# Routing-table order on the vector, tensor and sync engines, and one store semaphore per early group in the first feed-forward layer

A Trainium2 kernel in raw Bass, reviewed for correctness before it was run.

## The reference

~~~python
import numpy as np
import jax
import jax.numpy as jnp
def _softmax(x, axis=-1):
    return jax.nn.softmax(x, axis=axis)
def _gelu(x):
    return jax.nn.gelu(x, approximate=True)
def _silu(x):
    return jax.nn.silu(x)
def _sigmoid(x):
    return jax.nn.sigmoid(x)
def _layernorm(x, axis=-1, eps=1e-05):
    m = jnp.mean(x, axis=axis, keepdims=True)
    v = jnp.var(x, axis=axis, keepdims=True)
    return (x - m) / jnp.sqrt(v + eps)
def _scatter_add(tgt, idx, src, axis=0):
    return tgt.at[idx].add(src)
def _segment_sum(src, seg, n):
    return jax.ops.segment_sum(src, seg, n)
kernel_name = 'mk_cond_seq_d4_seqx_r4_28f910'
def setup_inputs(seed: int=0):
    np.random.seed(seed)
    _w = jnp.asarray
    def _rec_inputs():
        import jax
        import jax.numpy as jnp
        _rk = jax.random.key(seed)
        x = -1.528e-05 + 0.9999 * jax.random.normal(jax.random.fold_in(_rk, 1), (64, 64, 512), jnp.float32)
        _lenS = 64 - jax.random.randint(jax.random.fold_in(_rk, 7), (64,), 0, max(1, 64 // 4) + 1, jnp.int32)
        _lenS2 = 64 - jax.random.randint(jax.random.fold_in(_rk, 8), (64,), 0, max(1, 64 // 4) + 1, jnp.int32)
        itok_B_1_2 = jax.random.randint(jax.random.fold_in(_rk, 11), (64,), 1, 3, jnp.int32)
        itok_B_17_1546 = jax.random.randint(jax.random.fold_in(_rk, 13), (64,), 17, 1547, jnp.int32)
        return (x, itok_B_1_2, itok_B_17_1546, _lenS)
    x, itok_B_1_2, itok_B_17_1546, _lenS = _rec_inputs()
    def _L0_cond_setup():
        import jax, jax.numpy as jnp
        import numpy as np
        H = 512
        K = 256
        R = 3
        B = 8
        S = 512
        LN_EPS = 1e-05
        key = jax.random.key(seed)
        ks = jax.random.split(key, 8)
        sd_d = 1.0 / np.sqrt(H)
        sd_u = 1.0 / np.sqrt(K)
        return {'role': jax.random.randint(ks[0], (B,), 0, R), 'hidden_states': jax.random.normal(ks[1], (B, S, H), dtype=jnp.float32), 'W_down': jax.random.uniform(ks[2], (R, H, K), jnp.float32, -sd_d, sd_d), 'b_down': jax.random.uniform(ks[3], (R, K), jnp.float32, -sd_d, sd_d), 'W_up': jax.random.uniform(ks[4], (R, K, H), jnp.float32, -sd_u, sd_u), 'b_up': jax.random.uniform(ks[5], (R, H), jnp.float32, -sd_u, sd_u), 'gamma': jnp.ones((R, H), jnp.float32), 'beta': jnp.zeros((R, H), jnp.float32)}
    _L0_cond_all = _L0_cond_setup()
    _L0_cond_in = {k: v for k, v in _L0_cond_all.items() if k in ('W_down', 'b_down', 'W_up', 'b_up', 'gamma', 'beta')}
    del _L0_cond_all
    def _L1_cond_setup():
        import jax, jax.numpy as jnp
        import numpy as np
        B, T, V = (8, 128, 512)
        H = 4 * V
        key = jax.random.key(seed)
        ks = jax.random.split(key, 16)
        s = lambda n: 1.0 / np.sqrt(n)
        inp = {'x': jax.random.uniform(ks[0], (B, T, V), dtype=jnp.float32), 'lens': jax.random.randint(ks[1], (B,), 1, T, dtype=jnp.int64), 'target_codes': jax.random.randint(ks[2], (B,), 0, V, dtype=jnp.int64), 'Wq': jax.random.normal(ks[3], (V, V), jnp.float32) * s(V), 'Wk': jax.random.normal(ks[4], (V, V), jnp.float32) * s(V), 'Wv': jax.random.normal(ks[5], (V, V), jnp.float32) * s(V), 'Wp': jax.random.normal(ks[6], (V, V), jnp.float32) * s(V), 'bp': jnp.zeros((V,), jnp.float32), 'cW1': jax.random.normal(ks[7], (V, H), jnp.float32) * s(V), 'cb1': jnp.zeros((H,), jnp.float32), 'cW2': jax.random.normal(ks[8], (H, V), jnp.float32) * s(H), 'cb2': jnp.zeros((V,), jnp.float32), 'mW1': jax.random.normal(ks[9], (2 * V, H), jnp.float32) * s(2 * V), 'mb1': jnp.zeros((H,), jnp.float32), 'mW2': jax.random.normal(ks[10], (H, V), jnp.float32) * s(H), 'mb2': jnp.zeros((V,), jnp.float32)}
        return inp
    _L1_cond_all = _L1_cond_setup()
    _L1_cond_in = {k: v for k, v in _L1_cond_all.items() if k in ('Wq', 'Wk', 'Wv', 'Wp', 'bp', 'cW1', 'cb1', 'cW2', 'cb2', 'mW1', 'mb1', 'mW2', 'mb2')}
    del _L1_cond_all
    def _L2_cond_setup():
        import jax, jax.numpy as jnp
        import numpy as np
        H = 512
        K = 256
        R = 3
        B = 8
        S = 512
        LN_EPS = 1e-05
        key = jax.random.key(seed)
        ks = jax.random.split(key, 8)
        sd_d = 1.0 / np.sqrt(H)
        sd_u = 1.0 / np.sqrt(K)
        return {'role': jax.random.randint(ks[0], (B,), 0, R), 'hidden_states': jax.random.normal(ks[1], (B, S, H), dtype=jnp.float32), 'W_down': jax.random.uniform(ks[2], (R, H, K), jnp.float32, -sd_d, sd_d), 'b_down': jax.random.uniform(ks[3], (R, K), jnp.float32, -sd_d, sd_d), 'W_up': jax.random.uniform(ks[4], (R, K, H), jnp.float32, -sd_u, sd_u), 'b_up': jax.random.uniform(ks[5], (R, H), jnp.float32, -sd_u, sd_u), 'gamma': jnp.ones((R, H), jnp.float32), 'beta': jnp.zeros((R, H), jnp.float32)}
    _L2_cond_all = _L2_cond_setup()
    _L2_cond_in = {k: v for k, v in _L2_cond_all.items() if k in ('W_down', 'b_down', 'W_up', 'b_up', 'gamma', 'beta')}
    del _L2_cond_all
    def _L3_cond_setup():
        import jax, jax.numpy as jnp
        import numpy as np
        B, S, H = (8, 512, 512)
        BN = 256
        E = 3
        LN_EPS = 1e-05
        key = jax.random.key(seed)
        ks = jax.random.split(key, 8)
        stream = jax.random.randint(ks[0], (B,), 0, E, dtype=jnp.int32)
        hidden_states = jax.random.normal(ks[1], (B, S, H), dtype=jnp.float32)
        W_down = jax.random.normal(ks[2], (E, H, BN), dtype=jnp.float32) * 0.02
        b_down = jnp.zeros((E, BN), dtype=jnp.float32)
        W_up = jax.random.normal(ks[3], (E, BN, H), dtype=jnp.float32) * 0.02
        b_up = jnp.zeros((E, H), dtype=jnp.float32)
        ln_w = jnp.ones((E, H), dtype=jnp.float32)
        ln_b = jnp.zeros((E, H), dtype=jnp.float32)
        return {'stream': stream, 'hidden_states': hidden_states, 'W_down': W_down, 'b_down': b_down, 'W_up': W_up, 'b_up': b_up, 'ln_w': ln_w, 'ln_b': ln_b}
    _L3_cond_all = _L3_cond_setup()
    _L3_cond_in = {k: v for k, v in _L3_cond_all.items() if k in ('W_down', 'b_down', 'W_up', 'b_up', 'ln_w', 'ln_b')}
    del _L3_cond_all
    return {'x': x, 'itok_B_1_2': itok_B_1_2, 'itok_B_17_1546': itok_B_17_1546, '_lenS': _lenS, 'L0_cond_W_down': _L0_cond_in['W_down'], 'L0_cond_b_down': _L0_cond_in['b_down'], 'L0_cond_W_up': _L0_cond_in['W_up'], 'L0_cond_b_up': _L0_cond_in['b_up'], 'L0_cond_gamma': _L0_cond_in['gamma'], 'L0_cond_beta': _L0_cond_in['beta'], 'L1_cond_Wq': _L1_cond_in['Wq'], 'L1_cond_Wk': _L1_cond_in['Wk'], 'L1_cond_Wv': _L1_cond_in['Wv'], 'L1_cond_Wp': _L1_cond_in['Wp'], 'L1_cond_bp': _L1_cond_in['bp'], 'L1_cond_cW1': _L1_cond_in['cW1'], 'L1_cond_cb1': _L1_cond_in['cb1'], 'L1_cond_cW2': _L1_cond_in['cW2'], 'L1_cond_cb2': _L1_cond_in['cb2'], 'L1_cond_mW1': _L1_cond_in['mW1'], 'L1_cond_mb1': _L1_cond_in['mb1'], 'L1_cond_mW2': _L1_cond_in['mW2'], 'L1_cond_mb2': _L1_cond_in['mb2'], 'L2_cond_W_down': _L2_cond_in['W_down'], 'L2_cond_b_down': _L2_cond_in['b_down'], 'L2_cond_W_up': _L2_cond_in['W_up'], 'L2_cond_b_up': _L2_cond_in['b_up'], 'L2_cond_gamma': _L2_cond_in['gamma'], 'L2_cond_beta': _L2_cond_in['beta'], 'L3_cond_W_down': _L3_cond_in['W_down'], 'L3_cond_b_down': _L3_cond_in['b_down'], 'L3_cond_W_up': _L3_cond_in['W_up'], 'L3_cond_b_up': _L3_cond_in['b_up'], 'L3_cond_ln_w': _L3_cond_in['ln_w'], 'L3_cond_ln_b': _L3_cond_in['ln_b']}
def reference(x, itok_B_1_2, itok_B_17_1546, _lenS, L0_cond_W_down, L0_cond_b_down, L0_cond_W_up, L0_cond_b_up, L0_cond_gamma, L0_cond_beta, L1_cond_Wq, L1_cond_Wk, L1_cond_Wv, L1_cond_Wp, L1_cond_bp, L1_cond_cW1, L1_cond_cb1, L1_cond_cW2, L1_cond_cb2, L1_cond_mW1, L1_cond_mb1, L1_cond_mW2, L1_cond_mb2, L2_cond_W_down, L2_cond_b_down, L2_cond_W_up, L2_cond_b_up, L2_cond_gamma, L2_cond_beta, L3_cond_W_down, L3_cond_b_down, L3_cond_W_up, L3_cond_b_up, L3_cond_ln_w, L3_cond_ln_b):
    import jax
    import jax.numpy as jnp
    def _L0_cond_ref(role, hidden_states, W_down, b_down, W_up, b_up, gamma, beta):
        import jax, jax.numpy as jnp
        import numpy as np
        H = 512
        K = 256
        R = 3
        B = 8
        S = 512
        LN_EPS = 1e-05
        h = jnp.einsum('bsh,bhk->bsk', hidden_states, W_down[role]) + b_down[role][:, None, :]
        h = jax.nn.gelu(h, approximate=False)
        u = jnp.einsum('bsk,bkh->bsh', h, W_up[role]) + b_up[role][:, None, :]
        y = hidden_states + u
        mean = jnp.mean(y, axis=-1, keepdims=True)
        var = jnp.mean(jnp.square(y - mean), axis=-1, keepdims=True)
        yn = (y - mean) * jax.lax.rsqrt(var + LN_EPS)
        return yn * gamma[role][:, None, :] + beta[role][:, None, :]
    def _L1_cond_ref(x, lens, target_codes, Wq, Wk, Wv, Wp, bp, cW1, cb1, cW2, cb2, mW1, mb1, mW2, mb2):
        import jax, jax.numpy as jnp
        import numpy as np
        B, T, V = (8, 128, 512)
        H = 4 * V
        scale = V ** (-0.5)
        q = x @ Wq
        k = x @ Wk
        v = x @ Wv
        attn = jnp.einsum('btd,bTd->btT', q, k) * scale
        attn = jax.nn.softmax(attn, axis=-1)
        attn_out = jnp.einsum('btT,bTd->btd', attn, v) @ Wp + bp
        target_embed = jax.nn.one_hot(target_codes, V, dtype=x.dtype)[:, None, :]
        cms_out = jax.nn.gelu(attn_out @ cW1 + cb1, approximate=False) @ cW2 + cb2
        cms_out = cms_out + target_embed
        concat = jnp.concatenate([attn_out, cms_out], axis=-1)
        modifier = jax.nn.gelu(concat @ mW1 + mb1, approximate=False) @ mW2 + mb2
        out = jnp.clip(x + cms_out + modifier, 0.0, 1.0)
        return out
    def _L2_cond_ref(role, hidden_states, W_down, b_down, W_up, b_up, gamma, beta):
        import jax, jax.numpy as jnp
        import numpy as np
        H = 512
        K = 256
        R = 3
        B = 8
        S = 512
        LN_EPS = 1e-05
        h = jnp.einsum('bsh,bhk->bsk', hidden_states, W_down[role]) + b_down[role][:, None, :]
        h = jax.nn.gelu(h, approximate=False)
        u = jnp.einsum('bsk,bkh->bsh', h, W_up[role]) + b_up[role][:, None, :]
        y = hidden_states + u
        mean = jnp.mean(y, axis=-1, keepdims=True)
        var = jnp.mean(jnp.square(y - mean), axis=-1, keepdims=True)
        yn = (y - mean) * jax.lax.rsqrt(var + LN_EPS)
        return yn * gamma[role][:, None, :] + beta[role][:, None, :]
    def _L3_cond_ref(stream, hidden_states, W_down, b_down, W_up, b_up, ln_w, ln_b):
        import jax, jax.numpy as jnp
        import numpy as np
        B, S, H = (8, 512, 512)
        BN = 256
        E = 3
        LN_EPS = 1e-05
        Wd = W_down[stream]
        bd = b_down[stream]
        Wu = W_up[stream]
        bu = b_up[stream]
        g = ln_w[stream]
        b = ln_b[stream]
        residual = hidden_states
        h = jnp.einsum('bsh,bhk->bsk', hidden_states, Wd) + bd[:, None, :]
        h = jax.nn.gelu(h, approximate=False)
        h = jnp.einsum('bsk,bkh->bsh', h, Wu) + bu[:, None, :]
        h = residual + h
        mean = jnp.mean(h, axis=-1, keepdims=True)
        var = jnp.mean(jnp.square(h - mean), axis=-1, keepdims=True)
        h = (h - mean) * jax.lax.rsqrt(var + LN_EPS)
        return h * g[:, None, :] + b[:, None, :]
    x = _L0_cond_ref(itok_B_1_2, x, L0_cond_W_down, L0_cond_b_down, L0_cond_W_up, L0_cond_b_up, L0_cond_gamma, L0_cond_beta)
    x = _L1_cond_ref(x, _lenS, itok_B_17_1546, L1_cond_Wq, L1_cond_Wk, L1_cond_Wv, L1_cond_Wp, L1_cond_bp, L1_cond_cW1, L1_cond_cb1, L1_cond_cW2, L1_cond_cb2, L1_cond_mW1, L1_cond_mb1, L1_cond_mW2, L1_cond_mb2)
    x = _L2_cond_ref(itok_B_1_2, x, L2_cond_W_down, L2_cond_b_down, L2_cond_W_up, L2_cond_b_up, L2_cond_gamma, L2_cond_beta)
    x = _L3_cond_ref(itok_B_1_2, x, L3_cond_W_down, L3_cond_b_down, L3_cond_W_up, L3_cond_b_up, L3_cond_ln_w, L3_cond_ln_b)
    return x
_drawn_inputs = setup_inputs
def setup_inputs(seed=0):
    import zlib
    import numpy as np
    out = dict(_drawn_inputs(seed))
    spreads = {'L0_cond_gamma': (1.0, 0.2),
     'L0_cond_beta': (0.0, 0.1),
     'L1_cond_bp': (0.0, 0.1),
     'L1_cond_cb1': (0.0, 0.1),
     'L1_cond_cb2': (0.0, 0.1),
     'L1_cond_mb1': (0.0, 0.1),
     'L1_cond_mb2': (0.0, 0.1),
     'L2_cond_gamma': (1.0, 0.2),
     'L2_cond_beta': (0.0, 0.1),
     'L3_cond_b_down': (0.0, 0.452),
     'L3_cond_b_up': (0.0, 0.1),
     'L3_cond_ln_w': (1.0, 0.2),
     'L3_cond_ln_b': (0.0, 0.1)}
    factors = {'L0_cond_b_down': 4.112, 'L2_cond_b_down': 3.162}
    for name, (base, spread) in spreads.items():
        noise = np.random.default_rng([zlib.crc32(name.encode()), seed]).standard_normal(out[name].shape)
        drawn = base * np.exp(spread * noise) if base else spread * noise
        out[name] = jnp.asarray(drawn.astype(out[name].dtype))
    for name, factor in factors.items():
        out[name] = (out[name] * factor).astype(out[name].dtype)
    return out
~~~

## The kernel before

This version passed the check below.

Parts that the change does not touch are left out, as marked.

~~~python
from contextlib import ExitStack
import concourse.bass as bass
from concourse import mybir
F32 = mybir.dt.float32
F32R = mybir.dt.float32r
I32 = mybir.dt.int32
ALU = mybir.AluOpType
ACT = mybir.ActivationFunctionType
AX = mybir.AxisListType.X
P = 128
NSEQ = 64
LEN = 64
D = 512
KD = D // P
BN = 256
KB = BN // P
ROLES = 3
HID = 4 * D
CH = HID // D
GS = 8
NG = NSEQ // GS + ROLES - 1
SLOTS = NG * GS
GT = GS * LEN // P
SROWS = LEN // GT
NROWS = NSEQ * SROWS
SB = 4
SBT = NSEQ * LEN // SB
TT = SBT // P
NH = SBT // 512
HT = TT // NH
XP = 4
XT = TT // XP
SEQ_SB = NSEQ // SB
LN_EPS = 1e-5
SCALE = float(D) ** -0.5
WROW = KD * BN + KB * D + KB
# ... lines 37 to 41 left out
        last = pe.matmul(out, ll, rh, start=False, stop=(i == len(terms) - 1))
    return last
class Tiles:
    def __init__(self, nc, base):
        self.nc, self.place, self.where = nc, base, {}
    def at(self, name, shape, offset, dt=F32):
        self.where[name] = offset
        return self.nc.alloc_sbuf_tensor_at(name, shape, dt, offset=offset)
    def new(self, name, shape, dt=F32):
        size = 4
        for n in shape[1:]:
            size *= n
        unit = 512 if size >= 2048 else 32
        offset = (self.place + unit - 1) // unit * unit
        self.place = offset + size
        return self.at(name, shape, offset, dt)
class Route:
    ROLES_OUT = 6
    SLOT_OUT = 21
    ROLE_ROW = 27
    FIRST_ROWS = 30
    RANK_OUT = 37
    CODES_OUT = 39
    TABLES = 45
    ALL = 49
    def __init__(self, nc, ctx, consts, roles, codes, cb2, at, bank):
        self.consts, self.roles, self.codes, self.cb2 = consts, roles, codes, cb2
        tiles = Tiles(nc, at)
        self.role_i = tiles.new("role_i", [NSEQ, 1], I32)
        self.role_f = tiles.new("role_f", [NSEQ, 1])
        self.role_c = tiles.new("role_c", [NSEQ, 1])
        self.iota3 = tiles.new("iota3", [NSEQ, ROLES])
        self.onehot = tiles.new("onehot", [NSEQ, ROLES])
        self.before = tiles.new("before", [NSEQ, NSEQ])
        self.ones = tiles.new("ones", [NSEQ, NSEQ])
        self.up_i = tiles.new("up_i", [NSEQ, ROLES], I32)
        self.up_r = tiles.new("up_r", [NSEQ, ROLES], I32)
        self.base = tiles.new("base", [NSEQ, ROLES])
        self.packed = tiles.new("packed", [NSEQ, ROLES])
# ... lines 81 to 92 left out
        self.at8 = tiles.new("at8", [NSEQ, GS])
        self.at_rows = tiles.new("at_rows", [NSEQ, GS, SROWS])
        self.iota_grp = tiles.new("iota_grp", [NSEQ, NG])
        self.at_group = tiles.new("at_group", [NSEQ, NG])
# ... lines 97 to 105 left out
        self.at_rank = tiles.new("at_rank", [NSEQ, NSEQ])
        self.codes_i = tiles.new("codes_i", [NSEQ, 1], I32)
        self.codes_f = tiles.new("codes_f", [NSEQ, 1])
        self.codes_b = tiles.new("codes_b", [NSEQ, P])
        self.feat = tiles.new("feat", [P, KD])
# ... lines 111 to 113 left out
        def sem(name):
            return ctx.enter_context(nc.semaphore(f"r_{name}"))
        self.role_in = sem("role_in")
        self.codes_in = sem("codes_in")
        self.cb2_in = sem("cb2_in")
        self.made = sem("made")
# ... lines 120 to 136 left out
        pool.iota(self.feat[:], pattern=[[P, KD]], base=0, channel_multiplier=1, **exact).then_inc(made, 1)
        pool.iota(self.slot_rows[:], pattern=[[P, NG]], base=NROWS, channel_multiplier=1, **exact).then_inc(made, 1)
        pool.wait_ge(made, 10)
        pool.affine_select(out=self.before[:], in_=self.before[:], compare_op=ALU.is_gt, fill=0.0,
                           base=0, pattern=[[1, NSEQ]], channel_multiplier=-1).then_inc(made, 1)
        pool.affine_select(out=ident[:], in_=ident[:], compare_op=ALU.not_equal, fill=1.0,
                           base=0, pattern=[[-1, P]], channel_multiplier=1).then_inc(made, 1)
    def dve_tables(self, v, src_row):
        tab_src, tab_dst, tab_row, target_bias, _ = self.consts
        steps = [0]
        def step(ins):
            ins.then_inc(self.dve, 1)
            steps[0] += 1
            v.wait_ge(self.dve, steps[0])
        step(v.memset(self.base[:], 0.0))
        step(v.memset(self.packed[:], 0.0))
        v.wait_ge(self.made, 12)
        v.wait_ge(self.codes_in, 16)
        step(v.tensor_copy(self.codes_f[:], self.codes_i[:]))
        v.wait_ge(self.role_in, 16)
        step(v.tensor_copy(self.role_f[:], self.role_i[:]))
        step(v.tensor_scalar(self.role_c[:], self.role_f[:], 0.0, float(ROLES - 1), ALU.max, ALU.min))
        step(v.tensor_scalar(self.onehot[:], self.iota3[:], self.role_c[:], None, ALU.is_equal))
        assert steps[0] == self.ROLES_OUT
        v.wait_ge(self.ranks, 1)
        within, count = self.ps_rank[0:NSEQ, 0:ROLES], self.ps_rank[0:NSEQ, ROLES:2 * ROLES]
        step(v.tensor_scalar(self.up_i[:], count, float(GS - 1), None, ALU.add))
        step(v.tensor_scalar(self.up_r[:], self.up_i[:], -GS, None, ALU.bitwise_and))
        step(v.tensor_copy(self.base[:, 1:2], self.up_r[:, 0:1]))
        step(v.tensor_tensor(self.base[:, 2:3], self.base[:, 1:2], self.up_r[:, 1:2], ALU.add))
        step(v.tensor_tensor(self.place[:], self.base[:], within, ALU.add))
        step(v.tensor_tensor(self.placed[:], self.place[:], self.onehot[:], ALU.mult))
        step(v.reduce_sum(self.slot[:], self.placed[:], axis=AX))
        step(v.tensor_copy(self.slot_i[:], self.slot[:]))
        step(v.tensor_scalar(self.in_group_i[:], self.slot_i[:], GS - 1, None, ALU.bitwise_and))
        step(v.tensor_copy(self.in_group[:], self.in_group_i[:]))
        step(v.tensor_tensor(self.group[:], self.slot[:], self.in_group[:], ALU.subtract))
        step(v.tensor_tensor(self.value[:], self.seq_off[:], self.slot[:], ALU.subtract))
        step(v.tensor_scalar(self.at8[:], self.iota8[:], self.in_group[:], None, ALU.is_equal))
        step(v.tensor_copy(self.at_rows[:], self.at8[:].rearrange("b (s a) -> b s a", a=1).broadcast_to([NSEQ, GS, SROWS])))
        step(v.tensor_scalar(self.at_group[:], self.iota_grp[:], self.group[:], self.value[:], ALU.is_equal, ALU.mult))
        assert steps[0] == self.SLOT_OUT
        step(v.tensor_scalar(self.past1[:], self.iota_grp[0:1, :], self.base[0:1, 1:2], None, ALU.is_ge))
        step(v.tensor_scalar(self.past2[:], self.iota_grp[0:1, :], self.base[0:1, 2:3], None, ALU.is_ge))
        step(v.tensor_tensor(self.role_at[:], self.past1[:], self.past2[:], ALU.add))
        for layer in range(3):
            step(v.tensor_scalar(tab_row[:, layer * NG:(layer + 1) * NG], self.role_at[:],
                                 float(ROLES * layer), None, ALU.add))
        assert steps[0] == self.ROLE_ROW
        v.wait_ge(self.slots, 1)
        step(v.scalar_tensor_tensor(out=self.rows[:], in0=self.ps_slot[:, 0:NG], scalar=float(SROWS),
                                    in1=self.slot_rows[:], op0=ALU.mult, op1=ALU.add))
        for j in range(2):
            step(v.tensor_scalar(src_row[j][:], self.rows[:, j:j + 1], float(NROWS - 1), None, ALU.min))
        assert steps[0] == self.FIRST_ROWS
        step(v.tensor_copy(self.packed[:, 1:2], count[:, 0:1]))
        step(v.tensor_tensor(self.packed[:, 2:3], self.packed[:, 1:2], count[:, 1:2], ALU.add))
        step(v.tensor_tensor(self.place[:], self.packed[:], within, ALU.add))
        step(v.tensor_tensor(self.placed[:], self.place[:], self.onehot[:], ALU.mult))
        step(v.reduce_sum(self.rank[:], self.placed[:], axis=AX))
        step(v.scalar_tensor_tensor(out=self.rank_off[:], in0=self.rank[:], scalar=-float(NSEQ), in1=self.slot[:],
                                    op0=ALU.add, op1=ALU.subtract))
        step(v.tensor_scalar(self.rank_at_group[:], self.iota_grp[:], self.group[:], self.rank_off[:],
                             ALU.is_equal, ALU.mult))
        assert steps[0] == self.RANK_OUT
        step(v.tensor_scalar(self.at_rank[:], self.iota_seq[:], self.rank[:], None, ALU.is_equal))
        step(v.tensor_copy(self.codes_b[:], self.codes_f[:].broadcast_to([NSEQ, P])))
        assert steps[0] == self.CODES_OUT
        step(v.tensor_scalar(tab_src[:, 0:NG], self.rows[:], float(NROWS - 1), None, ALU.min))
        step(v.tensor_copy(tab_dst[:, NG:2 * NG], self.rows[:]))
        v.wait_ge(self.rank_slots, 1)
        step(v.scalar_tensor_tensor(out=self.rank_rows[:], in0=self.ps_rank_slot[:, 0:NG], scalar=float(SROWS),
                                    in1=self.slot_rows[:], op0=ALU.mult, op1=ALU.add))
        step(v.tensor_copy(tab_dst[:, 0:NG], self.rank_rows[:]))
        step(v.scalar_tensor_tensor(out=self.live_rows[:], in0=self.rank_rows[:], scalar=float(NROWS),
                                    in1=self.rank_rows[:], op0=ALU.is_lt, op1=ALU.mult))
        step(v.tensor_copy(tab_src[:, NG:2 * NG], self.live_rows[:]))
        assert steps[0] == self.TABLES
        v.wait_ge(self.coded, 1)
        v.wait_ge(self.cb2_in, 16)
        for m in range(KD):
            step(v.tensor_scalar(target_bias[:, m, :], self.ps_codes[:, 0:NSEQ], self.feat[:, m:m + 1],
                                 self.cb2_sb[:, m:m + 1], ALU.is_equal, ALU.add))
        assert steps[0] == self.ALL
    def pe_tables(self, pe):
        pe.wait_ge(self.made, 12)
        pe.wait_ge(self.dve, self.ROLES_OUT)
        pe.matmul(self.ps_rank[0:NSEQ, 0:ROLES], self.before[:], self.onehot[:], start=True, stop=True)
        pe.matmul(self.ps_rank[0:NSEQ, ROLES:2 * ROLES], self.ones[:], self.onehot[:], start=True, stop=True)\
          .then_inc(self.ranks, 1)
        at_rows = self.at_rows[:].rearrange("b s r -> b (s r)")
        pe.wait_ge(self.dve, self.SLOT_OUT)
        pe.matmul(self.ps_slot[:, 0:NG], at_rows, self.at_group[:], start=True, stop=True).then_inc(self.slots, 1)
        pe.wait_ge(self.dve, self.RANK_OUT)
        pe.matmul(self.ps_rank_slot[:, 0:NG], at_rows, self.rank_at_group[:], start=True, stop=True)\
          .then_inc(self.rank_slots, 1)
        pe.wait_ge(self.dve, self.CODES_OUT)
        pe.matmul(self.ps_codes[:, 0:NSEQ], self.codes_b[:], self.at_rank[:], start=True, stop=True)\
          .then_inc(self.coded, 1)
class Ffn:
    DOWN = KD * BN
    HALF = GT // 2
    def __init__(self, nc, ctx, tag, consts, layers, small, at, bank, src, dst, w_packed, rows_packed, w_raw, gain, stores):
        self.consts, self.layers, self.src, self.dst = consts, layers, src, dst
        self.w_packed, self.rows_packed, self.w_raw = w_packed, rows_packed, w_raw
        self.NL = len(layers)
        self.NJ = NG * self.NL
        self.NX = len(at["x"])
        tiles = Tiles(nc, 0)
        self.x = [tiles.at(f"{tag}_x{i}", [P, GT, D], a) for i, a in enumerate(at["x"])]
        self.xT_hi = tiles.at(f"{tag}_xT_hi", [P, KD, 512], at["xT"], F32R)
# ... lines 248 to 272 left out
        def sem(name):
            return ctx.enter_context(nc.semaphore(f"{tag}_{name}"))
        self.x_in = [sem(f"x_in{u}") for u in range(2)]
        self.stored = [sem(f"stored{i}") for i in range(max(stores) + 1)]
        self.stores = stores
        self.w_in = [sem(f"w_in{u}") for u in range(2)]
        self.gain_in = [sem(f"gain_in{u}") for u in range(2)]
# ... lines 280 to 350 left out
    def pe_transposes(self, pe, j, halves=range(2)):
        for i in halves:
# ... lines 353 to 359 left out
            for t in range(self.HALF):
                for k in range(KD):
                    last = pe.transpose(self.turned[i][:, t, k * P:(k + 1) * P],
                                        self.x[j % self.NX][:, i * self.HALF + t, k * P:(k + 1) * P], self.consts[4][:])
            last.then_inc(self.tr_done, 1)
    def pe_down(self, pe, j, parts=range(KB)):
# ... lines 366 to 434 left out
    def act_norm(self, act, j, tiles):
        act.wait_ge(self.rstd_done, 2 * j + 2)
        x = self.x[j % self.NX]
        for t in tiles:
            act.activation(x[:, t, :], x[:, t, :], ACT.Identity,
# ... lines 440 to 467 left out
    def dve_residual(self, v, j, t):
        x = self.x[j % self.NX]
        v.wait_ge(self.up_done, GT * j + t + 1)
        v.tensor_tensor(x[:, t, :], self.bank_U[t % 2], x[:, t, :], ALU.add).then_inc(self.y_done, 1)
    def dve_statistics(self, v, j, t):
        v.wait_ge(self.y_done, GT * j + t + 1)
        v.bn_stats(self.stats[:, t, :], self.x[j % self.NX][:, t, :]).then_inc(self.bn_done, 1)
    def dve_aggregate(self, v, j):
        if j:
# ... lines 477 to 480 left out
    def dve_gain_shift(self, v, j, tiles, before):
        x, gain = self.x[j % self.NX], self.gain[j % 2]
        v.wait_ge(self.gain_in[j % 2], 16 * (j // 2 + 1))
        for t in tiles:
# ... lines 485 to 514 left out
    def pool_gain_shift(self, pool, j, halves=range(2)):
        x, gain, HALF = self.x[j % self.NX], self.gain[j % 2], self.HALF
        pool.wait_ge(self.gain_in[j % 2], 16 * (j // 2 + 1))
        for i in halves:
            ts = slice(i * HALF, (i + 1) * HALF)
            pool.wait_ge(self.norm_done, GT * j + (i + 1) * HALF)
            pool.tensor_tensor(x[:, ts, :], x[:, ts, :], gain[:, 0:1, :].broadcast_to([P, HALF, D]), ALU.mult)\
                .then_inc(self.mul_done, 1)
        for n, i in enumerate(halves):
            ts = slice(i * HALF, (i + 1) * HALF)
            pool.wait_ge(self.mul_done, 2 * j + n + 1)
            pool.tensor_tensor(x[:, ts, :], x[:, ts, :], gain[:, 1:2, :].broadcast_to([P, HALF, D]), ALU.add)\
                .then_inc(self.add_done, 1)
    def pool_gather(self, pool, j, ready, rows=NROWS):
        if j >= 2:
            pool.wait_ge(self.tr_done, 2 * (j - 2) + 2)
        if j >= self.NX:
            pool.wait_ge(self.stored[0], 16 * (j - self.NX + 2))
        if ready:
            pool.wait_ge(self.row_ready, ready)
        pool.indirect_dma_start(out=self.x[j % self.NX][:].rearrange("p t n -> p (t n)"), out_offset=None, in_=self.src[0:rows, :],
                                in_offset=bass.IndirectOffsetOnAxis(ap=self.src_row[j][:], axis=0))\
            .then_inc(self.x_in[j % 2], 16)
    def pool_scatter(self, pool, j):
        g = j % NG
        if self.NL > 1 and j >= self.NJ - 3:
            pool.wait_ge(self.last_add, self.HALF + GT * (j - self.NJ + 3))
            if j == self.NJ - 3:
                pool.wait_ge(self.add_done, 2 * j + 1)
        else:
            pool.wait_ge(self.add_done, 2 * j + 2)
        pool.wait_ge(self.out_row_ready, g + 1)
        pool.indirect_dma_start(out=self.dst, out_offset=bass.IndirectOffsetOnAxis(ap=self.dst_row[g][:], axis=0),
                                in_=self.x[j % self.NX][:].rearrange("p t n -> p (t n)"), in_offset=None)\
            .then_inc(self.stored[self.stores[g]], 16)
def program(nc, route_args, first_args, core_args, last_args):
    _, consts, roles, codes, cb2 = route_args
    _, _, early, units_a, units_b, units_c, fold_m, fold_v, bias_cols, x1_rows, x2_rows = core_args
    target_bias, ident = consts[3:]
    w_rows, _, places, raw_in = early
    w_raw = [w[:, 0:KD * D] for w in w_rows]
    loads, factor_pairs, fold_in, _ = first_args["fold"]
    NA, NBU, NC = 2 * CH + 1, 2 * CH + 1, CH
    TILES = KD * NH
    HTILES = 2 * CH * TILES
    V_BANK = (0, 1, 5, 6, 0, 1, 2, 3)
    S_BANK = (4, 7)
    SPOT = (range(TT), (0, 2, 4, 6, 1, 3, 5, 7))
    STORES = (0, 0, 0, 0, 1, 1, 2, 3, 4, 4)
    HALF = GT // 2
    F_BANK = ((4, 5, 6, 7, 4, 5, 6, 7), (0, 1, 2, 3, 6, 7, 2, 3))
    with ExitStack() as ctx:
        tiles = Tiles(nc, nc.sbuf_base)
        where = tiles.where
        def sb(name, shape, dt=F32, at=None):
            return tiles.new(name, shape, dt) if at is None else tiles.at(name, shape, at, dt)
        def sem(name):
            return ctx.enter_context(nc.semaphore(name))
        x_tok = sb("x_tok", [P, TT, D])
        cms = x_tok[:].rearrange("p t n -> p (t n)").rearrange("p (k n) -> p k n", k=KD)
        acc = sb("acc", [P, KD, SBT])
        xc_hi = sb("xc_hi", [P, KD, SBT], F32R)
        xc_lo = sb("xc_lo", [P, KD, SBT], F32R)
        o_hi = sb("o_hi", [P, KD, SBT], F32R, at=places["o_hi"])
        o_lo = sb("o_lo", [P, KD, SBT], F32R, at=places["o_lo"])
        xr = sb("xr", [P, KD, SBT], at=places["o_hi"])
# ... lines 581 to 584 left out
        w_hi, w_lo = {}, {}
        for to, s in ((w_hi, "A"), (w_lo, "A"), (w_hi, "C"), (w_hi, "B"), (w_lo, "B")):
            to[s] = sb(f"w_{'hi' if to is w_hi else 'lo'}{s}", [P, KD, D], F32R)
        w_lo["C"] = sb("w_loC", [P, KD, D], F32R, at=places["first_c"])
        x_first = sb("x_first", [P, TT, D], at=places["o_lo"])
# ... lines 590 to 599 left out
        pairs = [ctx.enter_context(nc.psum_tensor(f"pair{i}", [P, 2, 512], F32)) for i in range(4)]
        bank = [pairs[i // 2][:, i % 2, :] for i in range(8)]
        half = 4 * KD * 512
        first = Ffn(nc, ctx, "first", consts, (0,), tiles, {
# ... lines 604 to 607 left out
            pairs, first_args["src"], first_args["dst"], first_args["w_packed"], first_args["rows_packed"], w_rows,
            [tiles.at(f"first_gain{u}", [P, 2, D], places["first_c"] + 8 * D * u)[:] for u in range(2)], STORES)
        last = Ffn(nc, ctx, "last", consts, (1, 2), tiles, {
            "x": (where["x_tok"], where["x_tok"] + half, places["o_hi"], places["o_hi"] + half, places["o_lo"],
# ... lines 612 to 616 left out
            [w[:, KD * BN:KD * BN + 2 * D].rearrange("p (a n) -> p a n", a=2) for w in w_rows], [g % 2 for g in range(NG)])
        routed = Route(nc, ctx, consts, roles, codes, cb2, where["probs"], bank)
        assert routed.end <= where["probs"] + 3 * 4 * HT * P
        folded_at = [first.x[5 + f][:].rearrange("p t n -> p (t n)") for f in range(2)]
        HIDDEN = HTILES * SB
        x_in = [sem(f"x_in{i}") for i in range(XP)]
        bias_in = sem("bias_in")
        stored = [sem(f"stored{i}") for i in range(2)]
        end_stored = [sem(f"end_stored{i}") for i in range(2)]
        hi_done = {s: sem(f"hi_done{s}") for s in "ABC"}
# ... lines 627 to 662 left out
        fold_stored = [sem(f"fold_stored{f}") for f in range(2)]
        fin_done = sem("fin_done")
        def cols(n):
            return slice(n * 512, (n + 1) * 512)
        def tile(t):
            return slice(t * P, (t + 1) * P)
        block = ctx.enter_context(nc.Block())
        @block.sync
        def _(sp):
            def load_a(s, k, unit):
                sp.wait_ge(lo_done["A"], NA * s + k)
                sp.dma_start(w_raw[0], unit).then_inc(raw_in[0], 16)
            def load_bc(s, after_b, after_c, unit):
                sp.wait_ge(lo_done["B"], NBU * s + after_b)
                sp.wait_ge(lo_done["C"], NC * s + after_c)
                sp.dma_start(w_raw[1], unit).then_inc(raw_in[1], 16)
            def load_x(s, to):
                for i in ((0,), (1,), (2, 3), (4,))[s]:
                    sp.wait_ge(first.stored[i], 16 * STORES.count(i))
                for i in range(XP):
                    sp.dma_start(to[:, i * XT:(i + 1) * XT, :], x1_rows[s * SBT + i * XT * P:s * SBT + (i + 1) * XT * P, :]
                                 .rearrange("(t p) n -> p t n", p=P)).then_inc(x_in[i], 16)
            def store(s):
                for t in range(TT):
                    sp.wait_ge(fin_done, TT * s + t + 1)
                    sp.dma_start(x2_rows[s * SBT + t * P:s * SBT + (t + 1) * P, :], stage[:, SPOT[s == SB - 1][t], :])\
                      .then_inc((end_stored if s == SB - 1 else stored)[t % 2], 16)
            sp.dma_start(routed.role_i[:], roles).then_inc(routed.role_in, 16)
            for to, of, loaded in loads[0:2]:
                sp.dma_start(to, of).then_inc(loaded, 16)
            sp.dma_start(routed.codes_i[:], codes.rearrange("a n -> n a")).then_inc(routed.codes_in, 16)
            sp.dma_start(routed.cb2_sb[:], cb2).then_inc(routed.cb2_in, 16)
            for to, of, loaded in loads[2:4]:
                sp.dma_start(to, of).then_inc(loaded, 16)
            first.sp_load_rows(sp)
            sp.wait_ge(routed.dve, routed.ROLE_ROW)
            first.sp_load_down(sp, 0)
            first.sp_load_down(sp, 1)
            first.sp_load_bias(sp)
            first.sp_load_up(sp, 0)
            last.sp_load_bias(sp)
            sp.dma_start(bias[:], bias_cols).then_inc(bias_in, 16)
            for j in range(NG):
                if j + 2 < NG:
                    first.sp_load_down(sp, j + 2)
                if j >= 2:
                    first.sp_load_gain(sp, j - 2)
                if 1 <= j < 3:
                    f = j - 1
                    sp.wait_ge(fold_out[f], KD)
# ... lines 713 to 763 left out
        def _(pe):
# ... lines 765 to 864 left out
            def finish(s, tiles):
                for t in tiles:
# ... lines 867 to 875 left out
                        pe.wait_ge(fin_done, TT * s + t - 3)
                    for m in range(KD):
                        turn = pe.transpose(bank[F_BANK[s == SB - 1][t]][:, m * P:(m + 1) * P], acc[:, m, tile(t)], ident[:])
                    turn.then_inc(fin_mm, 1)
            def fold(f, tiles):
                left, right = factor_pairs[f]
                pe.wait_ge(fold_in[f], 32)
                for m in tiles:
                    if f and m < 2:
                        pe.wait_ge(fold_out[0], KD)
                    elif f:
                        pe.wait_ge(fold_out[1], m - 1)
                    for k in range(KD):
                        part = pe.matmul(bank[6 + m % 2 if f else 4 + m], left[:, k * D + m * P:k * D + (m + 1) * P],
                                         right[:, k * D:(k + 1) * D], start=(k == 0), stop=(k == KD - 1))
                    part.then_inc(fold_mm, 1)
            routed.pe_tables(pe)
            fold(0, range(KD))
            pe.wait_ge(routed.dve, routed.ALL)
            first.pe_transposes(pe, 0)
            fold(1, range(2))
            for j in range(NG):
                first.pe_down(pe, j)
                if j:
                    if j == 1:
                        pe.wait_ge(fold_out[1], KD)
                    role = first.role_of(pe, j - 1)
                    first.pe_up(pe, j - 1, range(1), role)
                if j + 1 < NG:
                    first.pe_transposes(pe, j + 1)
                    if j == 0:
                        fold(1, range(2, KD))
                    if j:
                        first.pe_up(pe, j - 1, range(1, GT), role)
            transposes(0, range(4))
# ... lines 911 to 972 left out
        def _(act):
# ... lines 974 to 1029 left out
            for j in range(NG):
                role = first.role_of(act, j)
                if j >= 2:
                    first.act_moments(act, j - 2)
                for m in range(KB):
                    first.act_gelu(act, j, m, role)
                if j + 1 < NG:
                    if j >= 2:
                        first.act_norm(act, j - 2, range(HALF))
                    for i in range(2):
                        first.act_transposed(act, j + 1, i)
                    if j >= 2:
                        first.act_norm(act, j - 2, range(HALF, GT))
                    if j == 0:
                        folded(1, range(2, KD))
                    if j + 2 < NG:
                        first.act_split_down(act, j + 2)
            for i in (0, 1):
                act.wait_ge(first.stored[i], 16 * STORES.count(i))
            transposed(0, range(4))
            first.act_norm(act, NG - 3, range(HALF))
            split("A", 1)
            transposed(0, range(4, TT))
            first.act_norm(act, NG - 3, range(HALF, GT))
            first.act_moments(act, NG - 2)
            act.wait_ge(first.up_done, GT * NG)
            split("B", 1)
            queried(0, 0)
            first.act_norm(act, NG - 2, range(GT))
            first.act_moments(act, NG - 1)
            act.wait_ge(first.stored[2], 16 * STORES.count(2))
            for s in range(SB):
                nb = (NBU + NC) * s
                valued(s, 0)
                valued(s, 1)
                softmax(s, 0)
                if s == 0:
                    first.act_norm(act, NG - 1, range(GT))
                queried(s, 1)
                split("A", NA * s + 2)
                valued(s, 2)
                valued(s, 3)
                turned(s, 0)
                softmax(s, 1)
                for t in range(4, TT):
                    valued(s, t)
                turned(s, 1)
                act.wait_ge(acc_init, KD * s + KD)
                attended(s, 0)
                attended(s, 1)
                split("B", nb + 3 if s else 2)
                if s == 0:
                    act.wait_ge(first.stored[4], 16 * STORES.count(4))
                for c in range(CH):
                    chunk(s, c)
                    split("A", NA * s + c + 3)
                    if s == 0 and c == 0:
                        split("C", 3)
                    act.wait_ge(out_mm, HTILES * s + TILES * c + TILES)
                    split("B", nb + c + 4)
                for r in range(TILES):
                    n, m = r // KD, r % KD
                    act.wait_ge(acc_done, HTILES * s + TILES * (CH - 1) + r + 1)
                    act.activation(xc_hi[:, m, cols(n)], cms[:, m, cols(n)], ACT.Copy).then_inc(chi_done, 1)
                for c in range(CH):
                    chunk(s, c + CH)
                    if c < CH - 1:
                        split("A", NA * s + c + 3 + CH)
                        split("C", nb + 2 * c + 4 + CH)
                        act.wait_ge(out_mm, HTILES * s + TILES * (c + CH) + TILES)
# ... lines 1100 to 1138 left out
        def _(v):
# ... lines 1140 to 1191 left out
            def finished(s, tiles):
                for t in tiles:
                    v.wait_ge(fin_mm, TT * s + t + 1)
                    v.tensor_scalar(stage[:, SPOT[s == SB - 1][t], :], bank[F_BANK[s == SB - 1][t]], 0.0, 1.0, ALU.max, ALU.min).then_inc(fin_done, 1)
            routed.dve_tables(v, first.src_row)
            first.dve_rows(v)
            first.dve_split_down(v, 0)
# ... lines 1199 to 1239 left out
            for s in range(SB):
# ... lines 1241 to 1246 left out
                if s:
                    for i in range(2):
                        v.wait_ge(stored[i], 8 * TT * s)
                for c in range(CH):
                    hidden_lo(s, c)
# ... lines 1252 to 1353 left out
        def _(pool):
            routed.pool_make(pool)
            pool.memset(first.raw_rows[:], 0.0).then_inc(first.rows_zeroed, 1)
            first.pool_consts(pool)
            last.pool_consts(pool)
            first.pool_picks(pool)
            pool.wait_ge(routed.dve, routed.FIRST_ROWS)
            first.pool_gather(pool, 0, 0)
            first.pool_gather(pool, 1, 0)
            pool.wait_ge(routed.dve, routed.ALL)
            first.pool_rows(pool, 0, 2)
            last.pool_rows(pool, NG, 0)
# ... lines 1366 to 1368 left out
                    if j + 2 == 4:
                        pool.wait_ge(first.rows_lo, 1)
                    if 5 <= j + 2 < 7:
                        pool.wait_ge(fold_stored[j - 3], 16)
                    first.pool_gather(pool, j + 2, min(j + 1, NG - 2))
                if j >= 2:
                    first.pool_rstd_shift(pool, j - 2)
                if j >= 3:
                    first.pool_gain_shift(pool, j - 3)
                    first.pool_scatter(pool, j - 3)
            first.pool_rstd_shift(pool, NG - 2)
            first.pool_gain_shift(pool, NG - 3)
            first.pool_scatter(pool, NG - 3)
            first.pool_rstd_shift(pool, NG - 1)
            for j in range(NG - 2, NG):
                first.pool_gain_shift(pool, j)
                first.pool_scatter(pool, j)
            for i in (3, 4):
                pool.wait_ge(first.stored[i], 16 * STORES.count(i))
            for s in range(SB):
                pool.wait_ge(xraw_done, TT * s + TT)
                if s:
                    pool.wait_ge(fin_mm, TT * s)
                for m in range(KD):
                    pool.tensor_copy(acc[:, m, :], xr[:, m, :]).then_inc(acc_init, 1)
                pool.wait_ge(av_mm, TILES * s + TILES)
                for m in range(KD):
                    pool.tensor_copy(cms[:, m, :].rearrange("p (b l) -> p b l", l=LEN),
                                     target_bias[:, m, s * SEQ_SB:(s + 1) * SEQ_SB]
                                     .rearrange("p (b a) -> p b a", a=1).broadcast_to([P, SEQ_SB, LEN]))\
                        .then_inc(init_done, 1)
            pool.memset(last.raw_rows[:], 0.0).then_inc(last.rows_zeroed, 1)
            def gather(g):
                early = (GS * g + GS - 1) // SEQ_SB < SB - 1
                for i in range(2):
                    if early:
                        pool.wait_ge(stored[i], 8 * TT * (SB - 1))
                    else:
                        pool.wait_ge(end_stored[i], 8 * TT)
# ... lines 1408 to 1430 left out
            for u in range(2):
                pool.wait_ge(last.stored[u], 16 * (NG // 2))
asked = {}
def route(nc, consts, roles, codes, cb2):
    asked["route"] = (nc, consts, roles, codes, cb2)
def ffn_layers(nc, tag, consts, layers, src, mid, dst, w_packed, rows_packed, w_raw, fold=None):
    asked[tag] = {"src": src, "dst": dst, "w_packed": w_packed, "rows_packed": rows_packed, "fold": fold}
    if tag == "last":
        program(nc, asked["route"], asked["first"], asked["core"], asked["last"])
# ... lines 1440 to 1449 left out
def build(nc, x, roles, codes, cb2, wqT, wkT, wvT, wp, w_packed, rows_packed,
          units_a, units_b, units_c, bias_cols, out):
    def scratch(name, shape):
        return nc.dram_tensor(name, shape, F32, kind="Internal").ap()
# ... lines 1454 to 1458 left out
    with ExitStack() as ctx:
        def sb(name, shape, dt=F32):
            return ctx.enter_context(nc.sbuf_tensor(name, shape, dt))
# ... lines 1462 to 1470 left out
        raw_in = [ctx.enter_context(nc.semaphore(f"raw_in{i}")) for i in range(2)]
        fold_in = [ctx.enter_context(nc.semaphore(f"fold_in{i}")) for i in range(2)]
        loads = [(factors[i][:].rearrange("p (k n) -> p k n", k=KD), w.rearrange("(k p) n -> p k n", p=P), fold_in[i // 2])
                 for i, w in enumerate((wqT, wkT, wvT, wp))]
        loads.append((first_c[:], units_c[0], raw_in[1]))
        ffn_layers(nc, "first", consts, (0,), x, None, x1, w_packed, rows_packed, w_raw,
                   fold=(loads, ((factors[0], factors[1]), (factors[2], factors[3])), fold_in, raw_in))
        core_layer(nc, consts, (w_raw, first_c, places, raw_in), units_a, units_b, units_c, fold_m, fold_v, bias_cols,
                   x1.rearrange("a (t n) -> (a t) n", n=D), x2.rearrange("a (t n) -> (a t) n", n=D))
        ffn_layers(nc, "last", consts, (1, 2), x2, mid, out, w_packed, rows_packed, w_raw)
def kernel(x, itok_B_1_2, itok_B_17_1546, _lenS,
# ... lines 1482 to 1518 left out
    for name, a in host.items():
        arrays[f"in_{name}"] = np.ascontiguousarray(a)
        args[name] = nc.dram_tensor(f"in_{name}", a.shape, mybir.dt.from_np(a.dtype), kind="ExternalInput").ap()
    out = nc.dram_tensor("out_rows", (NROWS + NG * P, GT * D), F32, kind="ExternalOutput").ap()
# ... lines 1523 to 1526 left out
~~~

## The change

The change shortens the start of the kernel and loosens the buffer recycling of the first layer. The codes conversion moves off the path to the role and slot tables, and the codes and bias loads go ahead of the four weight-factor loads. One tile of the first weight product fills the tensor engine's wait for the rank tables. The first layer's scatters get finer store semaphores, so a gather that reuses an `x` tile waits only for the scatter that last read that tile.

~~~diff
--- before.py
+++ after.py
@@ -55,13 +55,13 @@
         offset = (self.place + unit - 1) // unit * unit
         self.place = offset + size
         return self.at(name, shape, offset, dt)
 class Route:
-    ROLES_OUT = 6
-    SLOT_OUT = 21
-    ROLE_ROW = 27
-    FIRST_ROWS = 30
-    RANK_OUT = 37
+    ROLES_OUT = 5
+    SLOT_OUT = 20
+    ROLE_ROW = 26
+    FIRST_ROWS = 29
+    RANK_OUT = 36
     CODES_OUT = 39
     TABLES = 45
     ALL = 49
     def __init__(self, nc, ctx, consts, roles, codes, cb2, at, bank):
@@ -150,10 +150,8 @@
             v.wait_ge(self.dve, steps[0])
         step(v.memset(self.base[:], 0.0))
         step(v.memset(self.packed[:], 0.0))
         v.wait_ge(self.made, 12)
-        v.wait_ge(self.codes_in, 16)
-        step(v.tensor_copy(self.codes_f[:], self.codes_i[:]))
         v.wait_ge(self.role_in, 16)
         step(v.tensor_copy(self.role_f[:], self.role_i[:]))
         step(v.tensor_scalar(self.role_c[:], self.role_f[:], 0.0, float(ROLES - 1), ALU.max, ALU.min))
         step(v.tensor_scalar(self.onehot[:], self.iota3[:], self.role_c[:], None, ALU.is_equal))
@@ -199,8 +197,10 @@
         step(v.tensor_scalar(self.rank_at_group[:], self.iota_grp[:], self.group[:], self.rank_off[:],
                              ALU.is_equal, ALU.mult))
         assert steps[0] == self.RANK_OUT
         step(v.tensor_scalar(self.at_rank[:], self.iota_seq[:], self.rank[:], None, ALU.is_equal))
+        v.wait_ge(self.codes_in, 16)
+        step(v.tensor_copy(self.codes_f[:], self.codes_i[:]))
         step(v.tensor_copy(self.codes_b[:], self.codes_f[:].broadcast_to([NSEQ, P])))
         assert steps[0] == self.CODES_OUT
         step(v.tensor_scalar(tab_src[:, 0:NG], self.rows[:], float(NROWS - 1), None, ALU.min))
         step(v.tensor_copy(tab_dst[:, NG:2 * NG], self.rows[:]))
@@ -226,8 +226,10 @@
           .then_inc(self.ranks, 1)
         at_rows = self.at_rows[:].rearrange("b s r -> b (s r)")
         pe.wait_ge(self.dve, self.SLOT_OUT)
         pe.matmul(self.ps_slot[:, 0:NG], at_rows, self.at_group[:], start=True, stop=True).then_inc(self.slots, 1)
+    def pe_ranks(self, pe):
+        at_rows = self.at_rows[:].rearrange("b s r -> b (s r)")
         pe.wait_ge(self.dve, self.RANK_OUT)
         pe.matmul(self.ps_rank_slot[:, 0:NG], at_rows, self.rank_at_group[:], start=True, stop=True)\
           .then_inc(self.rank_slots, 1)
         pe.wait_ge(self.dve, self.CODES_OUT)
@@ -528,9 +530,9 @@
     def pool_gather(self, pool, j, ready, rows=NROWS):
         if j >= 2:
             pool.wait_ge(self.tr_done, 2 * (j - 2) + 2)
         if j >= self.NX:
-            pool.wait_ge(self.stored[0], 16 * (j - self.NX + 2))
+            pool.wait_ge(self.stored[self.stores[j - self.NX]], 16)
         if ready:
             pool.wait_ge(self.row_ready, ready)
         pool.indirect_dma_start(out=self.x[j % self.NX][:].rearrange("p t n -> p (t n)"), out_offset=None, in_=self.src[0:rows, :],
                                 in_offset=bass.IndirectOffsetOnAxis(ap=self.src_row[j][:], axis=0))\
@@ -559,9 +561,9 @@
     HTILES = 2 * CH * TILES
     V_BANK = (0, 1, 5, 6, 0, 1, 2, 3)
     S_BANK = (4, 7)
     SPOT = (range(TT), (0, 2, 4, 6, 1, 3, 5, 7))
-    STORES = (0, 0, 0, 0, 1, 1, 2, 3, 4, 4)
+    STORES = (0, 1, 2, 3, 4, 4, 5, 6, 7, 7)
     HALF = GT // 2
     F_BANK = ((4, 5, 6, 7, 4, 5, 6, 7), (0, 1, 2, 3, 6, 7, 2, 3))
     with ExitStack() as ctx:
         tiles = Tiles(nc, nc.sbuf_base)
@@ -676,9 +678,9 @@
                 sp.wait_ge(lo_done["B"], NBU * s + after_b)
                 sp.wait_ge(lo_done["C"], NC * s + after_c)
                 sp.dma_start(w_raw[1], unit).then_inc(raw_in[1], 16)
             def load_x(s, to):
-                for i in ((0,), (1,), (2, 3), (4,))[s]:
+                for i in ((0, 1, 2, 3), (4,), (5, 6), (7,))[s]:
                     sp.wait_ge(first.stored[i], 16 * STORES.count(i))
                 for i in range(XP):
                     sp.dma_start(to[:, i * XT:(i + 1) * XT, :], x1_rows[s * SBT + i * XT * P:s * SBT + (i + 1) * XT * P, :]
                                  .rearrange("(t p) n -> p t n", p=P)).then_inc(x_in[i], 16)
@@ -687,13 +689,11 @@
                     sp.wait_ge(fin_done, TT * s + t + 1)
                     sp.dma_start(x2_rows[s * SBT + t * P:s * SBT + (t + 1) * P, :], stage[:, SPOT[s == SB - 1][t], :])\
                       .then_inc((end_stored if s == SB - 1 else stored)[t % 2], 16)
             sp.dma_start(routed.role_i[:], roles).then_inc(routed.role_in, 16)
-            for to, of, loaded in loads[0:2]:
-                sp.dma_start(to, of).then_inc(loaded, 16)
             sp.dma_start(routed.codes_i[:], codes.rearrange("a n -> n a")).then_inc(routed.codes_in, 16)
             sp.dma_start(routed.cb2_sb[:], cb2).then_inc(routed.cb2_in, 16)
-            for to, of, loaded in loads[2:4]:
+            for to, of, loaded in loads[0:4]:
                 sp.dma_start(to, of).then_inc(loaded, 16)
             first.sp_load_rows(sp)
             sp.wait_ge(routed.dve, routed.ROLE_ROW)
             first.sp_load_down(sp, 0)
@@ -889,9 +889,11 @@
                         part = pe.matmul(bank[6 + m % 2 if f else 4 + m], left[:, k * D + m * P:k * D + (m + 1) * P],
                                          right[:, k * D:(k + 1) * D], start=(k == 0), stop=(k == KD - 1))
                     part.then_inc(fold_mm, 1)
             routed.pe_tables(pe)
-            fold(0, range(KD))
+            fold(0, range(1))
+            routed.pe_ranks(pe)
+            fold(0, range(1, KD))
             pe.wait_ge(routed.dve, routed.ALL)
             first.pe_transposes(pe, 0)
             fold(1, range(2))
             for j in range(NG):
@@ -1043,9 +1045,9 @@
                     if j == 0:
                         folded(1, range(2, KD))
                     if j + 2 < NG:
                         first.act_split_down(act, j + 2)
-            for i in (0, 1):
+            for i in (3, 4):
                 act.wait_ge(first.stored[i], 16 * STORES.count(i))
             transposed(0, range(4))
             first.act_norm(act, NG - 3, range(HALF))
             split("A", 1)
@@ -1056,9 +1058,9 @@
             split("B", 1)
             queried(0, 0)
             first.act_norm(act, NG - 2, range(GT))
             first.act_moments(act, NG - 1)
-            act.wait_ge(first.stored[2], 16 * STORES.count(2))
+            act.wait_ge(first.stored[5], 16 * STORES.count(5))
             for s in range(SB):
                 nb = (NBU + NC) * s
                 valued(s, 0)
                 valued(s, 1)
@@ -1078,9 +1080,9 @@
                 attended(s, 0)
                 attended(s, 1)
                 split("B", nb + 3 if s else 2)
                 if s == 0:
-                    act.wait_ge(first.stored[4], 16 * STORES.count(4))
+                    act.wait_ge(first.stored[7], 16 * STORES.count(7))
                 for c in range(CH):
                     chunk(s, c)
                     split("A", NA * s + c + 3)
                     if s == 0 and c == 0:
@@ -1382,9 +1384,9 @@
             first.pool_rstd_shift(pool, NG - 1)
             for j in range(NG - 2, NG):
                 first.pool_gain_shift(pool, j)
                 first.pool_scatter(pool, j)
-            for i in (3, 4):
+            for i in (6, 7):
                 pool.wait_ge(first.stored[i], 16 * STORES.count(i))
             for s in range(SB):
                 pool.wait_ge(xraw_done, TT * s + TT)
                 if s:
~~~

## The check

The check is the build for the chip, then a run in the instruction-level simulator with its race detector on. The run must end, and the outputs must be finite and agree with the reference within bounds. The ways it can end:

A. it passes
B. a data race: two accesses to the same memory (SBUF, PSUM or DRAM) that nothing orders, a PSUM bank conflict among them
C. a semaphore race: a wait that different increments can meet, or an increment or clear that is not ordered with a wait and can change what the wait sees
D. deadlock or hang: instructions wait on each other for ever, whether the build finds the cycle, the simulator stops, or the run times out
E. NaN or inf turns up in an output or on the way
F. wrong values: finite, but they differ from the reference by more than the check allows
G. a read of memory that was never written or still holds another tile's data, or an access out of bounds
H. the build refuses the kernel: no space, an operand or instruction that the hardware rules do not allow, or a check of the builder such as low-precision accumulation
I. the chip stops the program with an error

## The review, before the run

**Step counts in `dve_tables`.**
- Two memsets, `role_f`, `role_c` and `onehot` give 5, which is `ROLES_OUT`.
- Fifteen steps follow to 20, six to 26, three to 29 and seven to 36. All match the new constants and their asserts.
- `at_rank`, `codes_f` and `codes_b` make 39, so `CODES_OUT`, `TABLES` (45) and `ALL` (49) stay.
- `codes_f` is read only by `codes_b`, and the `codes_in` wait moves with the copy.

**Cycles at the start.** PE now runs the rank and slot matmuls, then `fold(0, range(1))`, then `pe_ranks`.
- The fold waits for `fold_in[0]` at 32. SP issues those two loads before its own `ROLE_ROW` wait.
- DVE reaches `RANK_OUT` with only `made`, `role_in`, `ranks` and `slots`, then `CODES_OUT` with `codes_in`. None of these needs the fold, so there is no cycle.
- `loads[0:4]` excludes the fifth load as before, and each `fold_in` still totals 32. The `fold_mm` order is unchanged.

**PSUM during the early fold tile.** This place deserves the least trust. `fold(0, range(1))` writes bank 4 while DVE may still read `ps_rank` and `ps_slot`. Before, `CODES_OUT` had ended those reads.
- `ps_rank_slot` and `ps_codes` were already read by DVE beside all of fold 0 in banks 4 to 7, so those two lie in banks 0 to 3.
- The line placing `ps_rank` and `ps_slot` is not shown. Four separate names fed from `bank`, and a fold starting at `4 + m`, point to banks 0 to 3 for all four. If either were in bank 4, this would be a PSUM race.

**Gather reuse.** NG is 10. The old wait `16 * (j - self.NX + 2)`, together with `first.x[5 + f]`, points to NX = 7.
- At gather J, Pool has issued scatters 0 to J-6. With NX = 7 the old wait therefore demanded every scatter issued.
- Gathers 7, 8 and 9 overwrite the tiles of groups 0, 1 and 2. They now wait for `stored[0]`, `stored[1]` and `stored[2]` at 16.
- Each of those semaphores has exactly one DMA, issued earlier on Pool, so the wait is unambiguous and reachable.
- The `last` instance appears to keep ten `x` tiles, since both its layers use `x[j % NX]` in place. If so, `j >= self.NX` is never true in its gathers.

**Mapping of the store waits.** `STORES` is now (0,1,2,3,4,4,5,6,7,7).
- `load_x`: slot minus rank is at most 14, so the four sub-batches need groups up to 3, 5, 7 and 9. Indices (0,1,2,3), (4,), (5,6) and (7,) cover the same groups as before.
- ACT: old (0,1) meant groups 0 to 5 and new (3,4) means groups 3 to 5. Groups 0 to 2 are ordered through Pool's waits, gather 9, PE's transposes and `act_transposed(act, 9, i)`.
- The core layer's first input also came through `load_x(0)`, which waited for groups 0 to 3. Its consumers therefore know group 3 although gather 9 no longer waits for it.
- ACT's `stored[5]` is group 6 and its `stored[7]` is groups 8 and 9. Pool's (6,7) is groups 7, 8 and 9. All equal the old sets.
- The shared semaphores 4 and 7 are waited at `16 * STORES.count(i)`, which is 32 and their full total.

**DRAM overlap.** Padding rows use `NROWS + g * P + p`, distinct per group, so scatters in flight together do not collide.

**Resources and numerics.** Three more semaphores are taken out of the 256 on the core, of which some are reserved. No arithmetic, shape or dtype changes.

**Remaining doubt.** A `first.stored[...]` wait in hidden code that kept its old index would wait for the wrong group or for a count that never comes. Every visible use was updated consistently.

A 86%, B 7%, C 1%, D 3%, E 0.5%, F 1%, G 0.5%, H 1%, I 0%.

Forecast: A

## The result

The version passed the check. It also gave the right result on a Trainium2 chip.

## Which parts matter

Each of these was run through the same check:

- the change without its part at lines 532 to 563 (from `pool.wait_ge(self.stored[0], 16 * (j - self.NX + 2))`) of the kernel before: was refused by the build ("IndexError: list index out of range /   line 1441, in ffn_layers: program(nc, asked["route"], asked["first"], asked["core"], asked["last"]) /   line 672, in program: @block.sync")
- the change without its part at lines 680 to 695 (from `for i in ((0,), (1,), (2, 3), (4,))[s]:`) of the kernel before: passed the check
- the change without its part at lines 1060 to 1386 (from `act.wait_ge(first.stored[2], 16 * STORES.count(2))`) of the kernel before: failed with a data race ("RaceCondition: Single-core race (core 0) / WRITE(acc_55) without proper synchronization with prior op READ(first_x0_84) that updates first_stored6 to 16, but this WRITE only waited on first_stored6 >= 0. The prior op is SDMA packets on SWDGE queue 0 (qPoolDynamic) engines 0,1,2,3,4,5,6,7,8,9,10,11,12,13,14,15 (#17 on engine 0). / Prior Instruction I-21167 :  PL DMACopy out=[dt.float32@x1_set:[[2048, 2304], [1, 2048]]] in=[dt.float32@first_x0_84_set:[[2048, 128], [1, 2048]], dt.int32@first_dst_row7_123_set:[[1, 128], [1, 1]], R[Pool_last_index_21165]] que")

## Why

The change holds because, as far as the printed code shows, each renamed wait still names the scatters that its reader or writer depends on and that no other wait orders, and because the vector engine's reordered steps match the counts that the tensor engine waits for.

**Gather reuse.** The race report in the last run pairs `first_x0_84` with `first_dst_row7_123`. Group 7 therefore uses `x[0]`, and with `first.x[5 + f]` for `f` in 0 and 1 this gives NX = 7. Gathers 7, 8 and 9 reuse the tiles of groups 0, 1 and 2. With `STORES = (0, 1, 2, 3, 4, 4, 5, 6, 7, 7)`, `pool.wait_ge(self.stored[self.stores[j - self.NX]], 16)` waits on semaphores 0, 1 and 2, each fed by a single scatter.

A wait for 16 on the old shared `stored[0]` would not have been enough. The Trainium skill, page "DMA: Bandwidth & Descriptors", says that two DMAs in flight on one semaphore can fill each other's count. That variant was not run. Semaphores 4 and 7 still serve two groups each, but every visible wait on them asks for `16 * STORES.count(i)`, which is 32.

**The table and its users.** Leaving out the new `STORES` together with the gather wait ends in an `IndexError`. The old table has five semaphores, and `load_x` then asks for index 5 at `s` = 2.

**Reuse by the core layer.** The run without the later ACT and Pool edits decides this place. Under the new table the old Pool indices `(3, 4)` mean groups 3 to 5, so group 7 is not covered. The check reported `WRITE(acc_55)` against the scatter's `READ(first_x0_84)`, "only waited on first_stored6 >= 0". The report as printed does not show the writing instruction; the visible first write of `acc` is Pool's `tensor_copy` from `xr`. Pool had issued that scatter itself, but issue is not completion. In the version under review, `for i in (6, 7):` waits for groups 7, 8 and 9.

**Loads of the rows.** `load_x` now waits for groups 0 to 3, 4 and 5, 6 and 7, then 8 and 9, as before. Leaving out this edit, together with the reordered SP loads, still passed, although `load_x(0)` then waited for group 0 only. Either other waits cover the reads of `x1`, or the check did not see the missing order. The runs do not say which.

**Route tables.** Steps reach 5, 20, 26, 29, 36 and 39, matching the constants. A miscount would meet an `assert` at build. `codes_f` is written at step 38 and read by `codes_b` at step 39.

**Early fold tile.** In code order PE issues the `ps_slot` matmul, waits for `fold_in[0]` at 32, then waits for `RANK_OUT`. SP issues the two factor loads before its own `ROLE_ROW` wait, and DVE reaches steps 36 and 39 without needing the fold. There is no cycle.

The fold writes bank 4 while DVE may still read the rank results. The clean run shows no reported conflict, but the line that places `ps_rank` and `ps_slot` is left out. Their banks stay an inference, and the early fold tile was not run on its own.

The first ACT edit, from `(0, 1)` to `(3, 4)`, drops groups 0 to 2 from that wait. The review orders those through gather 9 and the tensor engine's transposes; no run left out that edit alone.

## On a chip

The version also gave the right result on a Trainium2 chip, but that run shows only the timings it met. The variant with the old `load_x` indices passed the simulator check and no chip run of it is shown. The Trainium skill, page "DMA: Bandwidth & Descriptors", says that only the full completion count means a DMA's data has landed, so that pass does not prove the shorter waits safe.

## The review in hindsight

The forecast was right. The deciding step was the translation of each visible wait into group numbers under both tables, ending in "Pool's (6,7) is groups 7, 8 and 9. All equal the old sets." The run that kept the old later ACT and Pool indices shows that this was the place to look: it failed with a race on group 7's scatter. The review's inference that NX = 7 is confirmed by `first_x0` appearing with `first_dst_row7` in that report.

The review named the PSUM bank of the rank tables as least trusted and gave the condition under which it would race. No run isolates that place, and the clean pass only shows that no conflict was reported. Its closing doubt, a wait that keeps an old index, describes the mechanism of the failing run, though it named the outcome as a wrong group or a count that never comes and did not say which buffer would race.

One step leaned on `load_x(0)` waiting for groups 0 to 3 to inform later readers. With that edit left out the check still passed, so that link agrees with the printed wait but was not shown to be needed.

## What to carry to other kernels

When DMAs are spread over more semaphores, translate every wait back into the set of transfers it covers, under the old table and the new one. An old index can still build and run while covering the wrong transfer; here one set of such waits led to a race, while another set passed without showing why. Issuing a DMA does not protect its source from a later write by the engine that issued it; check that such a write is ordered after the DMA's read of it, for example by a wait for the DMA's full completion count, made by that engine or by one it has waited for. Before waiting on a smaller count to release a buffer sooner, check that no other DMA in flight on that semaphore can fill the count; giving that DMA its own semaphore, as here, ensures it.
